# A change to a kernel

A Trainium2 kernel in raw Bass. Each change is traced through the code before it is run; then its result is given, and at the end why.

## The inputs

The reference program's inputs, by name, type and shape:

~~~text
L0_attn_hidden_states: float32 [4, 512, 512]
L0_attn_Wq: float32 [512, 2048]
L0_attn_Wk: float32 [512, 2048]
L0_attn_Wv: float32 [512, 2048]
L0_attn_Wo: float32 [2048, 512]
L0_attn_bo: float32 [512]
L0_ffn_gate_w: float32 [8, 512]
L0_ffn_gate_proj_w: float32 [8, 256, 512]
L0_ffn_up_proj_w: float32 [8, 256, 512]
L0_ffn_down_proj_w: float32 [8, 512, 256]
L0_c: float32 [4, 512]
L0_wmod: float32 [512, 3072]
L1_attn_W_in: float32 [1024, 512]
L1_attn_W_out: float32 [512, 1024]
L1_attn_A_theta: float32 [2, 512, 16]
L1_attn_B_real: float32 [2, 512, 16]
L1_attn_B_imag: float32 [2, 512, 16]
L1_attn_C_real: float32 [2, 512, 16]
L1_attn_C_imag: float32 [2, 512, 16]
L1_attn_norm_w: float32 [512]
L1_ffn_w_gate: float32 [512, 2048]
L1_ffn_w_up: float32 [512, 2048]
L1_ffn_w_down: float32 [2048, 512]
L1_c: float32 [4, 512]
L1_wmod: float32 [512, 3072]
~~~

## The kernel

This version passes the check below. Parts that the changes do not touch are left out, as marked.

~~~python
from contextlib import ExitStack
import concourse.bass as bass
from concourse import mybir
F32 = mybir.dt.float32
F32R = mybir.dt.float32r
BF16 = mybir.dt.bfloat16
I32 = mybir.dt.int32
U32 = mybir.dt.uint32
ALU = mybir.AluOpType
ACT = mybir.ActivationFunctionType
AX_X = mybir.AxisListType.X
P = 128
NB = 4
S = 512
H = 512
NT = S // P
NC = H // P
GA = 8
GE = 8
GD = 4
HD = 64
VW = 2 * HD + 2
# ... lines 23 to 26 left out
HI, LO = 0, 1
# ... lines 28 to 32 left out
BASE_B = NSA * GA
BASE_D = BASE_B + NSB * GE
def layernorms(stage, g, b):
    nxt = {"A": 1, "B": 2}.get(stage)
    if stage == "C":
        return (2, b + 2) if b < 2 else (3, b - 2)
    if isinstance(g, int) and g == 0 and b < 2:
        return {"A": 0, "B": 1, "D": 3}[stage], b + 2
    if nxt and isinstance(g, int) and g == 7 and b >= 2:
        return nxt, b - 2
    return None
# ... lines 44 to 54 stand in the diff
    if isinstance(g, int) and g == 0:
        return {"A": None, "B": ("A", GA - 1, 3), "C": ("B", GE - 1, 3), "D": None}[stage]
    return stage, g - 1, 3
def plan_ring():
    at, n = {("ln", 0, 0, 0): 0, ("ln", 0, 0, 1): 2, ("ln", 0, 1, 0): 4, ("ln", 0, 1, 1): 6}, 8
    for stage, groups in (("A", GA), ("B", GE), ("C", 1), ("D", GD)):
        for g in range(groups):
            for b in range(NB):
                tail, ln = tail_of(stage, g, b), layernorms(stage, g, b)
                parts = [("tail", *tail)] if tail else []
                if ln:
                    halves = [("ln", *ln, 0), ("ln", *ln, 1)]
                    parts = {"A": halves[:1] + parts + halves[1:], "B": halves[:1] + parts + halves[1:],
                             "C": parts + halves, "D": halves + parts}[stage]
                for part in parts:
                    at[part] = n
                    n += NT if part[0] == "tail" else NC // 2
                rt = routed(stage, g, b)
                if rt is not None:
                    at[("rt", rt)] = n
                    n += 1
    at[("tail", "D", GD - 1, 3)] = n
    return at
RING = plan_ring()
def ln_end(k, b):
    return RING[("ln", k, b, 1)] + NC // 2
# ... lines 81 to 84 left out
def ring_before(stage, g, b):
    tail = tail_of(stage, g, b)
# ... lines 87 to 108 left out
def build(nc, x_in, wa, wbe, wdn, winout, coef, cT, wmod0, wmod1, gwT, bo, norm_w, out, rows_d):
    with ExitStack() as ctx:
# ... lines 111 to 116 left out
        stage = sb("stage", [P, 2, 1024])
        tmp = sb("tmp", [P, 2, S])
        row = sb("row", [P, 2, H])
        xn = sb("xn", [P, NT, H])
        ident = sb("ident", [P, P])
# ... lines 122 to 124 left out
        kcoef = sb("kcoef", [P, 8])
        st6 = sb("st6", [P, NT, 6])
        mv = sb("mv", [P, NT, 2])
        ve = sb("ve", [P, NT])
        na = sb("na", [P, NT])
        rstd = sb("rstd", [P, NT])
# ... lines 131 to 142 left out
        def shared(makers):
            outs = []
            for maker in makers:
                with ExitStack() as part:
                    outs.append(maker(lambda name, shape, dt=F32: part.enter_context(
                        nc.sbuf_tensor(name, shape, dt))))
            return outs
# ... lines 150 to 156 stand in the diff
            return a("wm", [P, 4, NC * H]), a("cin", [P, 5, 8, DS])
        def over_a(a):
            return (a("kt", [P, 2, 2, 256], F32R), a("vt", [P, 2, 2, 2, VW], F32R), a("qt", [P, 2, 2, S], F32R),
                    a("ot", [P, 2, 2, S], F32R), a("kvb", [P, 2, 2, 2, P], F32R), a("rr", [P, 2, S]),
                    a("bor", [P, H]))
        def over_b(a):
            return (a("sg", [P, 2, S]), a("pr", [P, 2, S]), a("ab", [P, 2, 2, S], F32R),
                    a("Wd", [P, 2, 2, 512], F32R), a("crow", [P, 3, H]), a("sqj", [P, S], BF16),
# ... lines 165 to 167 left out
        ((wm, cin), (kt, vt, qt, ot, kvb, rr, bor), (sg, pr, ab, Wd, crow, sqj, ct),
         (hh, mx, fl, ad)) = shared([over_pro, over_a, over_b, over_d])
        hold3 = sb("hold3", [P, 9000])
        wkv = W1a[:, :].rearrange("p (s c n) -> p s c n", s=2, c=NC)
        wq = W1b[:, 0:2048].rearrange("p (s c n) -> p s c n", s=2, c=NC)
        wo = W1b[:, 2048:4096].rearrange("p (s c n) -> p s c n", s=2, c=2)
        gu = W2[:, :].rearrange("p (i s u c n) -> p i s u c n", i=2, s=2, u=2, c=NC)
        M = W1b[:, :].rearrange("p (s c n) -> p s c n", s=2, c=NC)
# ... lines 176 to 181 stand in the diff
        YB = [0, 1, 4, 5, 6, 7]
        x_in_s = [sem(f"x_loaded{b}") for b in range(NB)]
        small_loaded = sem("small_loaded")
        bo_loaded = sem("bo_loaded")
# ... lines 186 to 205 left out
        crow_full = [sem(f"crow_full{i}") for i in range(3)]
        ring_full = sem("ring_full")
        ring_read = sem("ring_read")
        ring_done = sem("ring_done")
# ... lines 210 to 212 left out
        pq_mul = sem("pq_mul")
        pq_sum = sem("pq_sum")
        pq_add = sem("pq_added")
# ... lines 216 to 235 left out
        m_loaded = [sem(f"m_loaded{i}") for i in range(4)]
        m_scaled = sem("m_scaled")
# ... lines 238 to 246 left out
        c_add = sem("c_x_added")
# ... lines 248 to 259 left out
        def _(sp):
# ... lines 261 to 269 left out
            def raw(n, j, src, size):
                if not (isinstance(n, int) and n < 2):
                    sp.wait_ge(split_done, n - 1)
                sp.dma_start(stage[:, j % 2, 0:size], src).then_inc(stage_full[j % 2], 16)
# ... lines 274 to 281 left out
            def pro():
# ... lines 283 to 293 left out
                sp.dma_start(rows_d.rearrange("k b n -> b k n"), prow[:, :, :]).then_inc(rows_stored, 16)
# ... lines 295 to 306 left out
            def m_load(n):
                if n >= 4:
                    sp.wait_ge(m_used, n - 3)
                else:
                    sp.wait_ge(pj_full, 6 * NB * GA)
                sp.dma_start(mstage[:, n % 4, :], winout[n % 8]).then_inc(m_loaded[n % 4], 16)
# ... lines 313 to 338 left out
            def store(b):
                sp.wait_ge(ring_done, RING[("tail", "D", GD - 1, b)] + NT)
# ... lines 341 to 348 left out
        def _(pe):
# ... lines 350 to 357 left out
            def ring_slot(n, par):
                if not (isinstance(n, int) and n < 2):
                    pe.wait_ge(ring_read, n - 1)
                return TAIL[par]
            def par_of(stage, g, b, t):
                base = RING[("tail", stage, g if isinstance(g, int) else 1, b)]
                return (base + t) % 2
            def ln_transposes(ln, half):
                if ln is None:
                    return
                k, b = ln
                if half == 0:
                    pe.wait_ge(xn_ready, ln_index(k, b) + 1)
                for i in range(2):
# ... lines 372 to 378 stand in the diff
            def router(b):
                n = RING[("rt", b)]
                need_h(1, b)
                pe.wait_ge(gw_ready, 1)
                o = ring_slot(n, n % 2)
                for t in range(NT):
                    for c in range(NC):
                        last = mm3(o[:, t * 8:(t + 1) * 8], hcol(c, b, t), lambda s, c=c: gw[:, s, c, :],
                                   c == 0, c == NC - 1)
                last.then_inc(ring_full, 1)
            def extras(stage_, g, b):
                rt = routed(stage_, g, b)
                if rt is not None:
                    router(rt)
            def pro():
                pe.wait_ge(silu_c, 1)
                cols, rows = COL_KIND, ROW_PART
                for n in range(12):
# ... lines 397 to 399 left out
                    if kind in cols:
                        k, sc = 2 * layer + cols[kind] // 2, cols[kind] % 2
                        o = bank[0 if k == 0 else 1]
                        for m in range(NC):
                            at = ((k % 4) * 2 + sc) * 16 + m * NB
                            for c in range(NC):
                                last = pe.matmul(o[:, at:at + NB], w[:, c, m * P:(m + 1) * P],
                                                 scT[:, layer, c, :], start=c == 0, stop=c == NC - 1)
                        last.then_inc(col_full, 1)
                    if (layer, kind) in rows:
# ... lines 410 to 412 left out
                        for c in range(NC):
                            last = pe.matmul(bank[6 + i % 2][0:NB, :], scT[:, layer, c, :], w[:, c, :],
                                             start=c == 0, stop=c == NC - 1)
                        last.then_inc(rowp_full, 1)
# ... lines 417 to 420 left out
            def tail_a(g, b, n0):
# ... lines 422 to 425 left out
                for t in range(NT):
                    o = ring_slot(n0 + t, par_of("A", g, b, t))
                    for c in range(2):
                        last = mm3(o[:, :], lambda h, c=c: ot[:, h, c, t * P:(t + 1) * P],
                                   lambda h, c=c: wo[:, h, c, :], c == 0, c == 1)
                    last.then_inc(ring_full, 1)
            def tails(stage_, g, b):
                tail = tail_of(stage_, g, b)
# ... lines 434 to 437 left out
            def step_a(g, b):
                s = g * NB + b
                first = isinstance(g, int) and g == 0
# ... lines 441 to 446 left out
                def accumulate(t):
# ... lines 448 to 450 left out
                    for pair in range(2):
                        last = mm3(bank[4][:, pair * VW:(pair + 1) * VW],
# ... lines 453 to 455 left out
                    last.then_inc(kvmm, 1)
                for t in range(NT):
                    if not (first and b == 0 and t < 2):
                        pe.wait_ge(pj_lo, s * 6 + (t - 1))
                    for c in range(NC):
                        last = mm3(bank[t % 2][:, :], hcol(c, b, t), lambda h, c=c: wkv[:, h, c, :],
                                   c == 0, c == NC - 1)
                    last.then_inc(pj_full, 1)
# ... lines 464 to 467 left out
                for pair in range(2):
                    pe.wait_ge(pj_lo, s * 6 + (3 + pair))
                    for c in range(NC):
                        last = mm3(bank[pair][:, :], lambda h, c=c: wq[:, h, c, pair * P:(pair + 1) * P],
                                   hrow(c, b), c == 0, c == NC - 1)
                    last.then_inc(pj_full, 1)
# ... lines 474 to 486 left out
            def tail_b(e, b, n0):
# ... lines 488 to 491 left out
                for t in range(NT):
                    o = ring_slot(n0 + t, par_of("B", e, b, t))
                    for i in range(2):
                        last = mm3(o[:, :], lambda h, i=i: ab[:, h, i, t * P:(t + 1) * P],
                                   lambda h, i=i: Wd[:, h, i, :], i == 0, i == 1)
                    last.then_inc(ring_full, 1)
            def step_b(e, b):
                s = e * NB + b
                first = isinstance(e, int) and e == 0
                if first:
                    need_h(1, b)
                for i in range(2):
                    if b == 0:
                        pe.wait_ge(split_done, e * NSB + (BASE_B + i + 1))
                    if first and b == 0:
                        pe.wait_ge(pj_lo, 6 * NB * GA)
                        pe.wait_ge(r_max, 2 * NB * GA)
                    else:
                        pe.wait_ge(b_p, s * 2 + (i - 1))
                    for u, o, full in ((0, bank[i], bg_full), (1, bank[4 + i], bu_full)):
                        for c in range(NC):
                            last = mm3(o[:, :], lambda h, c=c: gu[:, i, h, u, c, :], hrow(c, b),
                                       c == 0, c == NC - 1)
                        last.then_inc(full, 1)
# ... lines 516 to 520 left out
                if first:
                    for n in range(4 * b, 4 * b + 4):
                        half, ic = n // 8, n % 8
                        pe.wait_ge(m_scaled, n + 1)
                        if n == 0:
                            pe.wait_ge(o_lo, 2 * NB * GA)
                        if n == 8:
                            pe.wait_ge(m_lo, 2)
                        for j in range(2):
                            m = 2 * half + j
                            last = pe.matmul(bank[6 + j][:, :], mstage[:, n % 4, m * P:(m + 1) * P],
                                             mstage[:, n % 4, 512:1024], start=ic == 0, stop=ic == 7)
                        last.then_inc(m_used, 1)
            def step_c(b):
                need_h(2, b)
                if b == 0:
                    pe.wait_ge(m_lo, 4)
                    pe.wait_ge(b_p, 2 * NB * GE)
                tails("C", 0, b)
                for t in range(NT):
# ... lines 541 to 543 left out
                    for c in range(NC):
                        last = mm3(bank[YB[n % 6]][:, :], hcol(c, b, t), lambda h, c=c: M[:, h, c, :],
                                   c == 0, c == NC - 1)
                    last.then_inc(y_full, 1)
                for half in range(2):
                    ln_transposes(layernorms("C", 0, b), half)
            def tail_d(g, b, n0):
# ... lines 551 to 554 left out
                for t in range(NT):
                    o = ring_slot(n0 + t, par_of("D", g, b, t))
                    for r in range(4):
                        last = mm3(o[:, :], lambda h, r=r: ad[:, r, h, t * P:(t + 1) * P],
                                   lambda h, r=r: wdd[:, h, r, :], r == 0, r == 3)
                    last.then_inc(ring_full, 1)
            def step_d(g, b):
                s = g * NB + b
                first = isinstance(g, int) and g == 0
# ... lines 564 to 567 left out
                for r in range(4):
# ... lines 569 to 572 left out
                    for u, o, full in ((0, bank[r % 2], dg_full), (1, bank[4 + r % 2], du_full)):
                        for c in range(NC):
                            last = mm3(o[:, :], lambda h, c=c: gud[r // 2][:, r % 2, h, u, c, :], hrow(c, b),
                                       c == 0, c == NC - 1)
                        last.then_inc(full, 1)
                    if b == 0 and r in (1, 2):
                        ln_transposes(layernorms("D", g, b), r - 1)
                if b > 0:
                    ln_transposes(layernorms("D", g, b), 0)
                    ln_transposes(layernorms("D", g, b), 1)
                tails("D", g, b)
            def epi():
                tail_d(GD - 1, 3, RING[("tail", "D", GD - 1, 3)])
            walk(pe, pro, step_a, step_b, step_c, step_d, epi)
        @block.scalar
        def _(act):
            def load_row(stage_, g, b):
                kind = {"A": R_GA0, "B": R_GB0, "D": R_GB1}[stage_]
                if stage_ == "A" and isinstance(g, int) and g == 0:
                    if b == 0:
                        act.wait_ge(rows_stored, 16)
                    if b >= 2:
                        act.wait_ge(ring_read, RING[("tail", "A", 0, b - 2)] + NT)
                elif isinstance(g, int) and g == 0 and b < 2:
                    prev = {"B": ("A", GA - 1), "D": ("B", GE - 1)}[stage_]
                    act.wait_ge(ring_read, RING[("tail", *prev, b + 2)] + NT)
                elif b >= 2:
                    act.wait_ge(ring_read, ring_at(stage_, g, b - 2) + NT)
                elif isinstance(g, int):
                    act.wait_ge(ring_read, RING[("tail", stage_, g - 1, b + 2)] + NT)
                else:
                    act.wait_ge(ring_read, g * (NB * NT) + (RING[("tail", stage_, 0, b + 2)] - NB * NT + NT))
                act.dma_start(row[:, b % 2, :], rows_d[kind, b, :].partition_broadcast(P)) \
                    .then_inc(row_full[b % 2], 16)
            def wsplit(count, j, dst, size):
                act.wait_ge(stage_full[j % 2], count)
                act.activation(dst, stage[:, j % 2, 0:size], ACT.Copy).then_inc(split_hi, 1)
            def split_a(g, j):
                dst = (W1a[:, 0:1024], W1a[:, 1024:2048], W1b[:, 0:1024], W1b[:, 2048:3072])[j]
                wsplit(g * 32 + 16 * (j // 2 + 1), j, dst, 1024)
            def split_b(e, j):
                dst = (W2[:, 0:1024], W2[:, 2048:3072], Wd[:, HI, 0, :], Wd[:, HI, 1, :])[j]
                wsplit(e * 32 + (8 * BASE_B + 16 * (j // 2 + 1)), j, dst, (1024, 1024, 512, 512)[j])
            def split_d(g, j):
                w = (W1a, W1a, W1b, W1b)[j] if j < 4 else None
                dst = w[:, (j % 2) * 2048:(j % 2) * 2048 + 1024] if j < 4 else \
                    W2[:, (j - 4) * 1024:(j - 3) * 1024]
                wsplit(g * 48 + (8 * BASE_D + 16 * (j // 2 + 1)), j, dst, 1024)
            def ln_out(ln, half):
                if ln is None:
                    return
                k, b = ln
                n0 = RING[("ln", k, b, half)]
                if k < 2:
                    act.wait_ge(col_done, (2, 8)[k])
                if n0 > 0:
                    act.wait_ge(ring_read, n0)
                for i in range(2):
                    n, c = n0 + i, 2 * half + i
                    act.wait_ge(ring_full, n + 1)
                    if n >= 2:
                        act.wait_ge(ring_done, n - 1)
                    act.activation(tmp[:, n % 2, :], TAIL[n % 2][:, :], ACT.Identity,
                                   scale=modc[:, k, 1, c, b:b + 1], bias=modc[:, k, 0, c, b:b + 1]) \
                        .then_inc(ring_read, 1)
                    act.wait_ge(ring_read, n + 1)
# ... lines 639 to 643 left out
            def extras(stage_, g, b):
                rt = routed(stage_, g, b)
                if rt is not None:
# ... lines 647 to 661 left out
            def crows(which, b):
                if b > 0 and which < 2:
                    act.wait_ge(pq_sum, NT * b)
                elif b > 0:
# ... lines 666 to 676 stand in the diff
            def step_a(g, b):
                s = g * NB + b
                first = isinstance(g, int) and g == 0
                last = isinstance(g, int) and g == GA - 1
                load_row("A", g, b)
                for t in range(NT):
                    act.wait_ge(pj_full, s * 6 + (t + 1))
                    if not (first and b == 0 and t < 2):
                        act.wait_ge(kvmm, s * 4 + (t - 1))
                    act.activation(kt[:, t % 2, HI, :], bank[t % 2][:, 0:256], ACT.Relu)
                    act.activation(vt[:, t % 2, HI, :, 0:P],
                                   bank[t % 2][:, 256:512].rearrange("p (a n) -> p a n", a=2), ACT.Copy) \
                        .then_inc(pj_hi, 1)
                if b == 3 and not last:
                    split_a(g + 1, 0)
                    split_a(g + 1, 1)
                if tail_of("A", g, b):
                    out_hi(s, 0)
                    out_hi(s, 1)
                for pair in range(2):
                    act.wait_ge(pj_full, s * 6 + (5 + pair))
                    if pair == 0 and not (first and b == 0):
                        act.wait_ge(nn_full, s * 4)
                    act.activation(qt[:, HI, pair, :], bank[pair][:, :], ACT.Relu).then_inc(pj_hi, 1)
                ln = layernorms("A", g, b)
# ... lines 702 to 706 left out
                for lo in (0, HD):
                    q = slice(lo, lo + HD)
                    act.activation(kvb[q, HI, :, 0, q], kv[q, :, q], ACT.Copy)
                    ins = act.activation(kvb[q, HI, :, 1, q], kv[q, :, P:P + 1].to_broadcast([HD, 2, HD]), ACT.Copy)
                ins.then_inc(kvb_hi, 1)
                ln_out(ln, 1)
                if b == 3:
                    if last:
# ... lines 715 to 718 left out
                if b == 0 and not first:
                    act.wait_ge(ring_full, ring_before("A", g, b) + NT)
                    split_a(g, 3)
                extras("A", g, b)
            def step_b(e, b):
                s = e * NB + b
                first = isinstance(e, int) and e == 0
                load_row("B", e, b)
                if first and b == 0:
                    for pair in range(2):
                        out_hi(NB * GA, pair)
                    act.wait_ge(kvmm, NT * NB * GA)
                for i in range(2):
                    act.wait_ge(bg_full, s * 2 + (i + 1))
                    if not (first and b == 0):
                        act.wait_ge(b_p, s * 2 + (i - 1))
                    act.activation(sg[:, i, :], bank[i][:, :], ACT.Silu).then_inc(b_silu, 1)
# ... lines 736 to 742 stand in the diff
                    act.wait_ge(ring_full, ring_before("B", e, b) + NT)
                for i in range(2):
                    act.wait_ge(b_p, s * 2 + (i + 1))
                    act.activation(ab[:, HI, i, :], pr[:, i, :], ACT.Copy).then_inc(b_hi, 1)
# ... lines 747 to 750 left out
                extras("B", e, b)
                if first and b in (1, 3):
                    for j in range(2):
                        m = (b - 1) + j
# ... lines 755 to 761 stand in the diff
                    act.wait_ge(y_full, n + 1)
                    if t == 0 and b > 0:
                        act.wait_ge(y_read, NT * b)
                    if n > 0:
# ... lines 766 to 768 left out
                ln_out(layernorms("C", 0, b), 0)
                ln_out(layernorms("C", 0, b), 1)
# ... lines 771 to 774 left out
            def step_d(g, b):
                s = g * NB + b
                first = isinstance(g, int) and g == 0
                ln = layernorms("D", g, b)
                load_row("D", g, b)
                def absolute(r):
                    act.wait_ge(d_h, s * 4 + (r + 1))
                    if r == 0:
                        if ln:
                            act.wait_ge(ring_full, ln_end(*ln))
                        if not (first and b == 0):
# ... lines 786 to 791 left out
                for r in range(4):
                    act.wait_ge(dg_full, s * 4 + (r + 1))
                    if first and b == 0 and r == 0:
                        act.wait_ge(ring_done, RING[("tail", "B", GE - 1, 3)] + NT)
                    if not (first and b == 0):
# ... lines 797 to 810 left out
                if tail_of("D", g, b):
                    act.wait_ge(ring_full, ring_before("D", g, b) + NT)
                if first and b == 0:
                    act.wait_ge(c_add, NT * NB)
                for r in range(4):
# ... lines 816 to 821 stand in the diff
        @block.vector
        def _(dve):
            def link(ins, sem_, count):
# ... lines 825 to 830 left out
            def take(n, par, after_act=False):
                if after_act:
                    dve.wait_ge(ring_read, n)
                dve.wait_ge(ring_full, n + 1)
                if not (isinstance(n, int) and n < 2):
                    dve.wait_ge(ring_done, n - 1)
            def inv_sqrt():
                seq(dve.tensor_scalar(rstd[:, :].bitcast(I32), ve[:, :].bitcast(I32), -0.5, MAGIC,
                                      ALU.mult, ALU.add), "ln")
                for _ in range(3):
                    seq(dve.tensor_tensor(na[:, :], ve[:, :], rstd[:, :], ALU.mult), "ln")
                    seq(dve.scalar_tensor_tensor(out=na[:, :], in0=na[:, :], scalar=-0.5, in1=rstd[:, :],
                                                 op0=ALU.mult, op1=ALU.mult), "ln")
                    seq(dve.scalar_tensor_tensor(out=rstd[:, :], in0=na[:, :], scalar=1.5, in1=rstd[:, :],
                                                 op0=ALU.add, op1=ALU.mult), "ln")
            def ln_stats(k, b, tiles):
                if 0 in tiles:
                    if k == 0:
                        dve.wait_ge(x_in_s[b], 16)
                    elif k == 3:
                        dve.wait_ge(c_add, NT * (b + 1))
                    else:
                        prev = {1: ("A", GA - 1), 2: ("B", GE - 1)}[k]
                        dve.wait_ge(ring_done, RING[("tail", *prev, b)] + NT)
                for t in tiles:
                    last = dve.bn_stats(st6[:, t, :], x[:, b * NT + t, :])
                seq(last, "ln")
                for t in tiles:
                    last = dve.bn_aggr(mv[:, t, :], st6[:, t, :])
                seq(last, "ln")
            def ln_rstd():
                seq(dve.tensor_scalar(ve[:, :], mv[:, :, 1], EPS, None, ALU.add), "ln")
                inv_sqrt()
            def ln_apply(k, b):
# ... lines 865 to 888 stand in the diff
                dve.tensor_copy(tmp[:, n % 2, 0:NT * 8], TAIL[n % 2][:, 0:NT * 8]).then_inc(ring_read, 1)
                dve.wait_ge(ring_done, n + 1)
                seq(dve.tensor_reduce(m4[:, 0, :], lg[:, :, :], AX_X, ALU.max), "rt")
# ... lines 892 to 894 left out
                seq(dve.tensor_reduce(m4[:, 0, :], pe8[:, :, :], AX_X, ALU.add), "rt")
                seq(dve.reciprocal(m4[:, 1, :], m4[:, 0, :]), "rt")
                seq(dve.tensor_tensor(pe8[:, :, :], pe8[:, :, :], m4[:, 1, :].unsqueeze(2).to_broadcast([P, NT, 8]),
                                      ALU.mult), "rt")
# ... lines 899 to 904 left out
                seq(dve.tensor_tensor(m4[:, 0, :], v8[:, :, 0], v8[:, :, 1], ALU.add), "rt")
                seq(dve.reciprocal(m4[:, 1, :], m4[:, 0, :]), "rt")
                seq(dve.tensor_tensor(sel[:, 0, :, :], sel[:, 0, :, :], sel[:, 1, :, :], ALU.add), "rt")
                seq(dve.tensor_tensor(pe8[:, :, :], pe8[:, :, :], m4[:, 1, :].unsqueeze(2).to_broadcast([P, NT, 8]),
# ... lines 909 to 917 stand in the diff
            def pro():
                for e in range(8):
                    dve.memset(iota8[:, e:e + 1], float(e))
                dve.wait_ge(small_loaded, 32)
                for j, other in ((1, 3), (2, 4)):
                    seq(dve.scalar_tensor_tensor(out=cin[:, j, :, :], in0=cin[:, 0, :, :], scalar=0.0,
                                                 in1=cin[:, j, :, :], op0=ALU.mult, op1=ALU.add), "p")
                    seq(dve.tensor_tensor(cin[:, j, :, :], cin[:, j, :, :], cin[:, other, :, :], ALU.mult), "p")
                seq(dve.tensor_tensor(cin[:, 1, :, :], cin[:, 1, :, :], cin[:, 2, :, :], ALU.subtract), "p")
                seq(dve.tensor_reduce(kcoef[:, :], cin[:, 1, :, :], AX_X, ALU.add), "p")
# ... lines 928 to 930 left out
                def columns(n, k, sc):
# ... lines 932 to 934 left out
                    dve.tensor_scalar(modc[:, k, sc, :, :], src, float(sc), None, ALU.add).then_inc(col_done, 1)
# ... lines 936 to 941 left out
                def gate(v, dst, done=None):
                    seq(dve.tensor_scalar(ptmp[:, 1, :], v, 0.0, 2.0, ALU.is_ge, ALU.mult), "p")
# ... lines 944 to 981 left out
            def tail_evac(stage_, g, b, t):
                tail = tail_of(stage_, g, b) if stage_ != "end" else ("D", GD - 1, 3)
# ... lines 984 to 993 left out
                if ts == "B":
                    dve.scalar_tensor_tensor(out=tmp[:, par, :], in0=TAIL[par][:, :],
                                             scalar=rwe[:, tb * NT + t:tb * NT + t + 1], in1=row[:, tb % 2, :],
                                             op0=ALU.mult, op1=ALU.mult).then_inc(ring_read, 1)
                elif ts == "A" and isinstance(tg, int) and tg == GA - 1:
# ... lines 999 to 1002 left out
                    dve.tensor_tensor(tmp[:, par, :], tmp[:, par, :], row[:, tb % 2, :], ALU.mult) \
                        .then_inc(ring_read, 1)
                else:
                    dve.tensor_tensor(tmp[:, par, :], TAIL[par][:, :], row[:, tb % 2, :], ALU.mult) \
                        .then_inc(ring_read, 1)
# ... lines 1008 to 1019 left out
            def step_a(g, b):
# ... lines 1021 to 1048 left out
                for lo in (0, HD):
# ... lines 1050 to 1052 left out
                    last = dve.tensor_tensor(kvb[q, LO, :, 1, q], kv[q, :, P:P + 1].to_broadcast([HD, 2, HD]),
                                             kvb[q, HI, :, 1, q].bitcast(F32), ALU.subtract)
                last.then_inc(kvb_lo, 1)
# ... lines 1056 to 1068 left out
            def split_b(e, i):
# ... lines 1070 to 1072 left out
                dve.tensor_tensor(W2[:, i * 2048 + 1024:(i + 1) * 2048], stage[:, i, :],
                                  W2[:, i * 2048:i * 2048 + 1024].bitcast(F32), ALU.subtract) \
                    .then_inc(split_done, 1)
            def step_b(e, b):
                s = e * NB + b
                if isinstance(e, int) and e == 0 and b == 0:
                    invert(NB * GA, 1)
                    for part in (normalise, out_lo):
                        for pair in range(2):
                            part(NB * GA, pair)
                ln = layernorms("B", e, b)
                stats(ln, range(NT))
                for i in range(2):
# ... lines 1086 to 1089 left out
                    dve.tensor_tensor(pr[:, i, :], sg[:, i, :], bank[4 + i][:, :], ALU.mult).then_inc(b_p, 1)
                    if b == 3 and not (isinstance(e, int) and e == GE - 1):
                        split_b(e + 1, i)
                    if ln and i == 0:
# ... lines 1094 to 1104 stand in the diff
                        link(dve.tensor_copy(rwe[:, :], rw[:, :, bass.ds(e, 1)].rearrange("p t a -> p (t a)")),
                             rwe_done, e)
                for i in range(2):
                    dve.wait_ge(b_hi, s * 2 + (i + 1))
                    dve.tensor_tensor(ab[:, LO, i, :], pr[:, i, :], ab[:, HI, i, :].bitcast(F32),
                                      ALU.subtract).then_inc(b_lo, 1)
                late("B", e, b)
# ... lines 1112 to 1119 left out
            def step_c(b):
                for t in range(NT):
                    tail_evac("C", 0, b, t)
                ln = layernorms("C", 0, b)
# ... lines 1124 to 1126 left out
                seq(dve.tensor_scalar(ve[:, :], ssum[:, :], 1.0 / H, EPS_RMS, ALU.mult, ALU.add), "ln")
                inv_sqrt()
                dve.wait_ge(crow_full[2], 16 * (b + 1))
                for t in range(NT):
                    n = NT * b + t
                    if n >= 4:
                        dve.wait_ge(c_add, n - 3)
# ... lines 1134 to 1140 stand in the diff
                if ln and b == 0:
                    stats(ln, range(NT))
                    ln_apply(*ln)
                for r in range(4):
                    dve.wait_ge(du_full, s * 4 + (r + 1))
                    dve.wait_ge(d_silu, s * 4 + (r + 1))
                    dve.tensor_tensor(hh[:, r, :], hh[:, r, :], bank[4 + r % 2][:, :], ALU.mult).then_inc(d_h, 1)
# ... lines 1148 to 1195 left out
        def _(pool):
            def lo_part(dst, src, hi):
                return pool.tensor_tensor(dst, src, hi.bitcast(F32), ALU.subtract)
            def wsplit(n, j, lo, hi, size):
# ... lines 1200 to 1202 left out
                lo_part(lo, stage[:, j % 2, 0:size], hi).then_inc(split_done, 1)
# ... lines 1204 to 1210 left out
            def split_d(g, j):
# ... lines 1212 to 1215 left out
                else:
                    at = (j - 4) * 1024
                    wsplit(n, j, W2[:, 2048 + at:2048 + at + 1024], W2[:, at:at + 1024], 1024)
            def ln_out(ln, half):
                if ln is None:
                    return
                k, b = ln
                for i in range(2):
                    n, c = RING[("ln", k, b, half)] + i, 2 * half + i
# ... lines 1225 to 1237 stand in the diff
                    n = RING[("rt", rt)]
                    pool.wait_ge(ring_read, n + 1)
                    pool.tensor_copy(lg[:, :, :], tmp[:, n % 2, 0:NT * 8].rearrange("p (t e) -> p t e", t=NT)) \
                        .then_inc(ring_done, 1)
            def add_tail(tail, n0):
                ts, tg, tb = tail
                key = RING[("tail", ts, tg if isinstance(tg, int) else 1, tb)]
                for t in range(NT):
                    pool.wait_ge(ring_read, n0 + t + 1)
                    xt = x[:, tb * NT + t, :]
                    pool.tensor_tensor(xt, xt, tmp[:, (key + t) % 2, :], ALU.add).then_inc(ring_done, 1)
            def tails(stage_, g, b):
                tail = tail_of(stage_, g, b)
                if tail:
                    add_tail(tail, ring_before(stage_, g, b))
            def pro():
                pool.memset(ident[:, :], 0.0).then_inc(zeroed, 1)
                pool.wait_ge(zeroed, 1)
                pool.affine_select(out=ident[:, :], in_=ident[:, :], compare_op=ALU.not_equal, fill=1.0, base=0,
                                   pattern=[[-1, P]], channel_multiplier=1).then_inc(const_ready, 1)
                pool.dma_start(prow[:, R_R1, :], norm_w.partition_broadcast(NB)).then_inc(nw_loaded, 16)
# ... lines 1259 to 1271 left out
            def step_a(g, b):
                if b == 3 and not (isinstance(g, int) and g == GA - 1):
                    for j in range(3):
                        split_a(g + 1, j)
                ln = layernorms("A", g, b)
                ln_out(ln, 0)
                tails("A", g, b)
# ... lines 1279 to 1281 left out
                extras("A", g, b)
            def step_b(e, b):
                ln = layernorms("B", e, b)
                ln_out(ln, 0)
                tails("B", e, b)
                if b == 0:
# ... lines 1288 to 1294 stand in the diff
                ln = layernorms("C", 0, b)
                for t in range(NT):
                    n = NT * b + t
                    pool.wait_ge(y_read, n + 1)
                    xt = x[:, NT * b + t, :]
                    pool.tensor_tensor(xt, xt, yn[n % 4], ALU.add).then_inc(c_add, 1)
                ln_out(ln, 0)
# ... lines 1302 to 1308 stand in the diff
                    split_d(0, 2)
                    split_d(0, 3)
                if b == 3 and not (isinstance(g, int) and g == GD - 1):
                    for j in range(4):
                        split_d(g + 1, j)
                ln = layernorms("D", g, b)
# ... lines 1315 to 1323 left out
            def epi():
                add_tail(("D", GD - 1, 3), RING[("tail", "D", GD - 1, 3)])
# ... lines 1326 to 1367 left out
~~~

## The check

Each version is built for the chip and then run in the instruction-level simulator with its race detector on. The run must end, and the outputs must be finite and agree with the reference within bounds. A version can fail by a data race, a semaphore race, a deadlock, NaN or inf, wrong values, a read of memory that it has not written, or a refusal by the build. The simulator fills memory that was never written with NaN and refuses most reads of bytes that still belong to an earlier tile.

## Change 1, to the kernel above

~~~diff
--- before.py
+++ after.py
@@ -44,11 +44,11 @@
 def ln_index(k, b):
     return k * NB + b
 def routed(stage, g, b):
-    if stage == "A" and isinstance(g, int) and g == GA - 1 and b == 3:
-        return 0
-    if stage == "B" and isinstance(g, int) and g == 0 and b < 3:
-        return b + 1
-    return None
+    return b if stage == "B" and isinstance(g, int) and g == 0 else None
+def gated_in(stage, g, b):
+    if stage == "B" and isinstance(g, int) and g == GE - 1 and b >= 2:
+        return b - 2
+    return {1: 2, 3: 3}.get(b) if stage == "C" else None
 def tail_of(stage, g, b):
     if b > 0:
         return (stage, g, b - 1) if stage != "C" else None
@@ -150,7 +150,8 @@
         (W1a, mstage) = shared([lambda a: a("W1a", [P, 4096], F32R), lambda a: a("mstage", [P, 4, 1024])])
         hold1 = sb("hold1", [P, 4096])
         W1b = sb("W1b", [P, 4096], F32R)
-        (W2, (prow, ptmp)) = shared([lambda a: a("W2", [P, 4096], F32R),
+        (W2, xw, (prow, ptmp)) = shared([lambda a: a("W2", [P, 4096], F32R),
+                                     lambda a: a("xw", [P, 2, NT, H]),
                                      lambda a: (a("prow", [NB, 6, H]), a("ptmp", [NB, 2, H]))])
         hold2 = sb("hold2", [P, 4096])
         def over_pro(a):
@@ -176,6 +177,10 @@
         gud = [w[:, :].rearrange("p (r s u c n) -> p r s u c n", r=2, s=2, u=2, c=NC) for w in (W1a, W1b)]
         wdd = W2[:, :].rearrange("p (s r n) -> p s r n", s=2, r=4)
         yn = [ct[:, 0, :], ct[:, 1, :], sg[:, 0, :], sg[:, 1, :]]
+        def xn_of(k, b):
+            if k == 2 and b >= 2:
+                return xw[:, b - 2, :, :]
+            return xn
         ab4 = xn
         bank = [ctx.enter_context(nc.psum_tensor(f"bank{i}", [P, 512], F32)) for i in range(8)]
         TAIL = bank[2:4]
@@ -372,7 +377,7 @@
                     n, c = RING[("ln", k, b, half)] + i, 2 * half + i
                     o = ring_slot(n, n % 2)
                     for t in range(NT):
-                        last = pe.transpose(o[:, t * P:(t + 1) * P], xn[:, t, c * P:(c + 1) * P], ident[:, :])
+                        last = pe.transpose(o[:, t * P:(t + 1) * P], xn_of(k, b)[:, t, c * P:(c + 1) * P], ident[:, :])
                     last.then_inc(ring_full, 1)
             def need_h(k, b):
                 pe.wait_ge(ring_done, ln_end(k, b))
@@ -666,11 +671,13 @@
                     act.wait_ge(y_read, NT * b)
                 act.dma_start(crow[:, which, :], rows_d[R_P1 + which, b, :].partition_broadcast(P)) \
                     .then_inc(crow_full[which], 16)
-            def ln_c_rows(stage_, g, b):
-                ln = layernorms(stage_, g, b)
-                if ln and ln[0] == 2:
-                    crows(0, ln[1])
-                    crows(1, ln[1])
+            def gated_rows(stage_, g, b):
+                if stage_ == "B" and gated_in("B", g, b) is not None:
+                    crows(0, gated_in("B", g, b))
+                    crows(1, gated_in("B", g, b))
+                if stage_ == "C" and b in (0, 3):
+                    crows(0, 2 + b // 3)
+                    crows(1, 2 + b // 3)
             def out_hi(s, pair):
                 act.wait_ge(o_num, s * 2 + (pair - 1))
                 act.activation(ot[:, HI, pair, :], bank[6 + pair][:, :], ACT.Copy).then_inc(o_hi, 1)
@@ -736,7 +743,12 @@
                     if b == 3 and not (isinstance(e, int) and e == GE - 1):
                         act.wait_ge(bu_full, s * 2 + (i + 1))
                         split_b(e + 1, i)
-                ln_c_rows("B", e, b)
+                gated_rows("B", e, b)
+                if first:
+                    for n in range(4 * b, 4 * b + 4):
+                        act.wait_ge(m_loaded[n % 4], 16 * (n // 4 + 1))
+                        act.activation(mstage[:, n % 4, 512:1024], mstage[:, n % 4, 512:1024], ACT.Copy,
+                                       scale=kcoef[:, n % 8:n % 8 + 1]).then_inc(m_scaled, 1)
                 ln = layernorms("B", e, b)
                 ln_out(ln, 0)
                 if tail_of("B", e, b):
@@ -755,7 +767,7 @@
                         act.wait_ge(m_used, 8 * (m // 2 + 1))
                         act.activation(M[:, HI, m, :], bank[6 + j][:, :], ACT.Copy).then_inc(m_hi, 1)
             def step_c(b):
-                ln_c_rows("C", 0, b)
+                gated_rows("C", 0, b)
                 crows(2, b)
                 for t in range(NT):
                     n = NT * b + t
@@ -816,6 +828,8 @@
                     act.wait_ge(d_sp, s * NSP + (NSP - 3 + r))
                     act.activation(ad[:, r, HI, :], hh[:, r, :], ACT.Copy).then_inc(d_hi, 1)
                 if b == 0:
+                    if first:
+                        act.wait_ge(pq_add, NT * NB)
                     split_d(g, 4)
                     split_d(g, 5)
             walk(act, pro, step_a, step_b, step_c, step_d, lambda: None)
@@ -865,24 +879,22 @@
                 n = ln_index(k, b)
                 if n > 0:
                     dve.wait_ge(ring_full, ln_end((n - 1) // NB, (n - 1) % NB))
-                if k == 2 and b > 0:
-                    dve.wait_ge(pq_add, NT * b)
-                if k == 3 and b == 0:
-                    dve.wait_ge(pq_add, NT * NB)
-                for t in range(NT):
-                    last = dve.tensor_scalar(xn[:, t, :], x[:, b * NT + t, :], mv[:, t, 0:1], rstd[:, t:t + 1],
+                if (k, b) in ((2, 1), (3, 0)):
+                    dve.wait_ge(pq_add, NT * (b if b else 2))
+                for t in range(NT):
+                    last = dve.tensor_scalar(xn_of(k, b)[:, t, :], x[:, b * NT + t, :], mv[:, t, 0:1], rstd[:, t:t + 1],
                                              ALU.subtract, ALU.mult)
                 last.then_inc(xn_ready, 1)
-            def ln_gated(k, b):
-                if k == 2:
-                    dve.wait_ge(ring_full, ln_end(k, b))
-                    dve.wait_ge(crow_full[0], 16 * (b + 1))
-                    dve.wait_ge(crow_full[1], 16 * (b + 1))
-                    for t in range(NT):
-                        dve.tensor_tensor(xn[:, t, :], xn[:, t, :], crow[:, 0, :], ALU.mult).then_inc(pq_mul, 1)
-                    for t in range(NT):
-                        dve.wait_ge(pq_mul, NT * b + t + 1)
-                        dve.tensor_tensor(xn[:, t, :], xn[:, t, :], crow[:, 1, :], ALU.add).then_inc(pq_sum, 1)
+            def gated(b):
+                xg = xn_of(2, b)
+                dve.wait_ge(ring_full, ln_end(2, b))
+                dve.wait_ge(crow_full[0], 16 * (b + 1))
+                dve.wait_ge(crow_full[1], 16 * (b + 1))
+                for t in range(NT):
+                    dve.tensor_tensor(xg[:, t, :], xg[:, t, :], crow[:, 0, :], ALU.mult).then_inc(pq_mul, 1)
+                for t in range(NT):
+                    dve.wait_ge(pq_mul, NT * b + t + 1)
+                    dve.tensor_tensor(xg[:, t, :], xg[:, t, :], crow[:, 1, :], ALU.add).then_inc(pq_sum, 1)
             def router(b):
                 n = RING[("rt", b)]
                 take(n, n % 2, True)
@@ -909,9 +921,8 @@
                                       ALU.mult), "rt")
                 seq(dve.tensor_tensor(rw[:, b * NT:(b + 1) * NT, :], pe8[:, :, :], sel[:, 0, :, :], ALU.mult), "rt")
             def late(stage_, g, b):
-                ln = layernorms(stage_, g, b)
-                if ln:
-                    ln_gated(*ln)
+                if gated_in(stage_, g, b) is not None:
+                    gated(gated_in(stage_, g, b))
                 rt = routed(stage_, g, b)
                 if rt is not None:
                     router(rt)
@@ -1094,11 +1105,6 @@
                         ln_apply(*ln)
                 for t in range(NT):
                     tail_evac("B", e, b, t)
-                if isinstance(e, int) and e == 0:
-                    for n in range(4 * b, 4 * b + 4):
-                        dve.wait_ge(m_loaded[n % 4], 16 * (n // 4 + 1))
-                        dve.tensor_scalar(mstage[:, n % 4, 512:1024], mstage[:, n % 4, 512:1024],
-                                          kcoef[:, n % 8:n % 8 + 1], None, ALU.mult).then_inc(m_scaled, 1)
                 if b == 0:
                     if not (isinstance(e, int) and e == 0):
                         dve.wait_ge(ring_read, ring_before("B", e, b) + NT)
@@ -1134,7 +1140,8 @@
                     dve.scalar_tensor_tensor(out=yn[n % 4], in0=bank[YB[n % 6]][:, :],
                                              scalar=rstd[:, t:t + 1], in1=crow[:, 2, :], op0=ALU.mult,
                                              op1=ALU.mult).then_inc(y_read, 1)
-                ln_gated(*ln)
+                if gated_in("C", 0, b) is not None:
+                    gated(gated_in("C", 0, b))
             def step_d(g, b):
                 s = g * NB + b
                 ln = layernorms("D", g, b)
@@ -1225,13 +1232,12 @@
                     pool.wait_ge(h_hi, ln_index(k, b) * NC + c + 1)
                     hs = slice(b * S, (b + 1) * S)
                     lo_part(hT[:, LO, c, hs], tmp[:, n % 2, :], hT[:, HI, c, hs]).then_inc(ring_done, 1)
-            def gated_add(ln):
-                if ln and ln[0] == 2:
-                    b = ln[1]
+            def gated_add(b):
+                if b is not None:
                     for t in range(NT):
                         pool.wait_ge(pq_sum, NT * b + t + 1)
                         xt = x[:, b * NT + t, :]
-                        pool.tensor_tensor(xt, xt, xn[:, t, :], ALU.add).then_inc(pq_add, 1)
+                        pool.tensor_tensor(xt, xt, xn_of(2, b)[:, t, :], ALU.add).then_inc(pq_add, 1)
             def extras(stage_, g, b):
                 rt = routed(stage_, g, b)
                 if rt is not None:
@@ -1288,7 +1294,7 @@
                     split_b(e, 2)
                     split_b(e, 3)
                 ln_out(ln, 1)
-                gated_add(ln)
+                gated_add(gated_in("B", e, b))
                 extras("B", e, b)
             def step_c(b):
                 tails("C", 0, b)
@@ -1302,7 +1308,7 @@
                 ln_out(ln, 1)
                 if b < 2:
                     split_d(0, b)
-                gated_add(ln)
+                gated_add(gated_in("C", 0, b))
             def step_d(g, b):
                 s = g * NB + b
                 if isinstance(g, int) and g == 0 and b == 0:
~~~

### Trace

**Step 1. The hunks in order.**
- `routed`: every router moves to stage B, group 0, step b. The new `gated_in` gives (B,7,2)→0, (B,7,3)→1, C1→2, C3→3. `plan_ring` reads `routed`, so ring numbers shift.
- `xw` [P,2,NT,H] joins the space of `W2`/`prow`, and `xn_of` selects it for ln (2,2) and (2,3).
- PE transposes read `xn_of(k, b)`.
- `gated_rows` replaces `ln_c_rows` (`crow`, `crow_full`, `pq_sum`).
- The `mstage` scaling moves from DVE to ACT (`m_loaded`, `kcoef`, `m_scaled`).
- ACT gains a `pq_add` wait of 16 before `split_d(g, 4)` in D0.
- `ln_apply` waits on `pq_add` only for (2,1) and (3,0); `gated(b)` replaces `ln_gated`.
- `late`, step_c and Pool's `gated_add` follow `gated_in`.

**Step 2. `xw` over `W2`.** `xw` takes 2·4·512·4 = 16384 bytes per partition, equal to `W2`, so the slot does not grow. Could ln (2,2) in C0 overwrite weights that PE still reads? The `gu` matmuls of (B,7,3) end in `bg_full`/`bu_full`; DVE multiplies `bank[4 + i]` for `b_p` in that step, before its step C. The exact waits of that product are in left-out lines, but ACT's `bg_full` wait and the product's need of both banks point the same way. At the other end, ACT's write of `W2` by `split_d(0,4)` waits for `pq_add` 16, after Pool's last read of `xw`. Pool's own halves come after its `gated_add` in program order, and behind ACT's by `split_hi`. `gated` waits `ring_full` at `ln_end(2, b)`, so the transposes have read `xw` before it is changed in place.

**Step 3. Reuse of `xn`.** (2,1) writes `xn` in (B,7,3) after `pq_add` 4, which is `gated_add(0)` in (B,7,2). (3,0) writes it in C2 after `pq_add` 8, which is `gated_add(1)` in (B,7,3). (2,2) and (2,3) have separate halves of `xw`. The dropped waits are covered.

**Step 4. `crow` and ACT scaling.** `crows(0, b)` waits `pq_sum` 4b: C0 loads b=2 after 8 (from `gated(1)`), C3 loads b=3 after 12 (from `gated(2)` in C1). Each precedes its `gated`. For `mstage`, ACT waits `m_loaded[n % 4]` at 16·(n//4+1), and PE waits `m_scaled` n+1. SP's reload waits `m_used` n−3, which PE supplies in the previous step, so no cycle shows. A per-partition scale on a Copy activation is a form the Trainium skill's ScalarE page allows (a [128,1] pointer operand).

**Step 5. `x` of block 3.** Pool now does `gated_add(3)` after the `c_add` of C3. Does `ln_stats(3, 3)`, waiting only `c_add` 16, read `x` too early? It runs in D0 step 1. ACT waits `pq_add` 16 at the end of D0 step 0, before its step 1 SiLUs, and DVE's products there wait `d_silu`. The place of stats within step 1 is left out; for b=0 alone it stands first. So this stays possible but unproven.

**Step 6. Ring numbers by hand.** Start n=8. A0 ends at 28; groups A1 to A6 add 16 each, giving 124. A7: steps end 128, 132, 140, 148, and no router now follows.

B0: step 0 has half 148, tail 150, half 154, rt0 at 156, ending 157. Step 1 has 157, tail (B,0,0) 159, half 163, rt1 165, ending 166. Step 2: tail (B,0,1) 166, rt2 170, ending 171. Step 3: tail (B,0,2) 171, rt3 175, ending 176.

B1: tail (B,0,3) 176, (B,1,0) 180, (B,1,1) 184. B2: step 0 has (B,1,3) at 192, so (B,1,2), taken in B1 step 3, is 188.

Before the change rt0 stood at 148 and nothing followed step 3's tail. Then (B,0,2) was 172, (B,0,3) 176 and (B,1,2) 188. The new rt3 therefore falls between tail (B,0,2) and tail (B,0,3), and the distance from (B,0,2) to (B,1,2) becomes 17 instead of 16.

**Step 7. Who assumes 16?** `load_row` for a loop-variable g and b<2 says `act.wait_ge(ring_read, g * (NB * NT) + (RING[("tail", stage_, 0, b + 2)] - NB * NT + NT))`. It extrapolates from group 0. For e=2, b=0 that is 32+171−16+4 = 191. Tail (B,1,2) occupies ring 188 to 191, so its fourth read raises `ring_read` to 192. Before the change the sum was 32+172−16+4 = 192, exact. For e=1 the value 175 is still right, and for b=1 the base 176 gives 196, which is right. For every loop trip from e=2 up, b=0 is short by one. An integer e uses the exact `RING[("tail", stage_, g - 1, b + 2)]`. Group B does run with a loop variable, as `bass.ds(e, 1)` and the `isinstance` tests show, though `walk` itself is left out.

**Step 8. Does another wait cover the missing count?** The DMA writes `row[:, 0, :]`. The reader is DVE's evacuation of tail tb=2, t=3, using `in1=row[:, tb % 2, :]`, which is also `row[:, 0, :]`.

In step (1,3) ACT waits `ring_full` at `ring_before + NT`, which shows PE finished the tile, not that DVE read it. Its later `b_p` waits name increments that DVE issues before `tail_evac`. Its `split_b` waits stage DMAs that hang on earlier `split_done`, also before the evacuations. `b_lo` comes after the evacuations, but no printed ACT line of this step waits for it; lines 747 to 750 are left out. So after `ring_read` 191 the row DMA may run while DVE reads the fourth tile. Nothing printed orders them.

**Step 9. Routers themselves.** `router(b)` needs h(1,b), which step_b already awaits. `rw` for block b is now written at the end of B0 step b, while its tail is evacuated one step later. The group-0 copy into `rwe` is in left-out lines, so whether it fits cannot be settled.

**Step 10. Forecast.** The off-by-one in `load_row` is concrete: the DMA into `row` against the DVE read of the same half, from trip e=2. It needs no rare schedule for a detector that follows ordering. The `rwe` copy and block 3 `x` remain unproven. A data race on `row` is expected.

Verdict before the run: it fails with a data race (chance of passing: 8 in 100).

### Result

The version failed with a data race.

~~~text
RaceCondition: Single-core race (core 0)
WRITE(row) without proper synchronization with prior op READ(row) which is DVE instruction #1263, but this WRITE is only synchronized with DVE instructions through #1262. The current op is SDMA packets on HWDGE queue of Activation (qActDynamicHW) engines 0,1,2,3,4,5,6,7,8,9,10,11,12,13,14,15 (#44 on engine 0).
Prior Instruction I-9965 : DVE TensorScalarPtr wait:S[ring_done]>=R[DVE_tmp_9951] out=[dt.float32@tmp_set+512:[[1024, 128], [1, 512]]] in=[dt.float32@bank3_set:[[512, 128], [1, 512]], dt.float32@rwe_set+11:[[16, 128], [1, 1]], dt.float32@row_set:[[1024, 128], [1, 512]]] op0=AluOpType.mult reverse0=False op1=AluOpType.mult reverse1=False apply_transpose=False is_tensor_scalar_addr=False is_scalar_tensor_tensor=True is_tensor_tensor_scan=False negate_second_output=False  update:S[ring_read]++1
Current Instruction I-7134 : ACT DMACopy wait:S[ring_read]>=R[Activation_tmp_7131] out=[dt.float32@row_set:[[1024, 128], [1, 512]]] in=[dt.float32@rows_d_set+2048:[[0, 128], [1, 512]]] queue=qActDynamicHW mode=Copy oob_is_err=True cce_op=AluOpType.bypass single_packet=False ant_dge_precooked=True  update:S[row_full0]+=16
~~~

## Trying a fix

Step 7 found it: `ring_read` one short for b=0. DVE #1263 reads `rwe_set+11` (tb=2, t=3) and `row_set`; the DMA I-7134, covered only through #1262, overwrites that half. The base must be group 1, past rt3, in `load_row`, the only printed group-0 extrapolation.

~~~diff
--- before.py
+++ after.py
@@ -607,5 +607,5 @@
                     act.wait_ge(ring_read, RING[("tail", stage_, g - 1, b + 2)] + NT)
                 else:
-                    act.wait_ge(ring_read, g * (NB * NT) + (RING[("tail", stage_, 0, b + 2)] - NB * NT + NT))
+                    act.wait_ge(ring_read, g * (NB * NT) + (RING[("tail", stage_, 1, b + 2)] - 2 * NB * NT + NT))
                 act.dma_start(row[:, b % 2, :], rows_d[kind, b, :].partition_broadcast(P)) \
                     .then_inc(row_full[b % 2], 16)
~~~

For stage B, b=0 the wait becomes 16g + 160: 192 at trip 2, as needed. Trip 1 waits 176 instead of 175, one count more, supplied by router 3's copy in the preceding step without this row load, so no cycle appears. Stages A and D and b=1 keep their values. The remaining risk is the block 3 `x` read by `ln_stats(3, 3)`, whose place is left out, and other late stages the first race hid. Chance of passing: 77 in 100.

The patched version failed with a data race.

~~~text
RaceCondition: Single-core race (core 0)
READ(x) without proper synchronization with prior op WRITE(x) which is Pool instruction #386, but this READ is only synchronized with Pool instructions through #382.
Prior Instruction I-11923 :  PL TensorTensor wait:S[pq_sum]>=9 out=[dt.float32@x_set+4096:[[8192, 128], [1, 512]]] in=[dt.float32@x_set+4096:[[8192, 128], [1, 512]], dt.float32@xw_set:[[4096, 128], [1, 512]]] op=AluOpType.add  update:S[pq_added]++1
Current Instruction I-11931 :  PL TensorTensor wait:S[c_y_read]>=9 out=[dt.float32@x_set+4096:[[8192, 128], [1, 512]]] in=[dt.float32@x_set+4096:[[8192, 128], [1, 512]], dt.float32@ct_set:[[1024, 128], [1, 512]]] op=AluOpType.add  update:S[c_x_added]++1
~~~

### A second try, on top of the first

The `row` race is gone; a second fault that it hid shows. I-11923 is `gated_add(2)` in C1, tile 0 of block 2 (`x_set+4096`, Pool #386). I-11931 is C2's `c_add` on that tile. It waits only `y_read` 9, which covers Pool through #382. Before change 1 block 2 was added in C0, and DVE awaited `pq_add` 12 in C1; `ln_apply` lost that wait. Pool must await `pq_add` 12 itself, beside the read. Two more orders on `x` may have slipped in the same way. C3 now runs `gated_add(3)` right after `c_add` 13 to 16, yet `pq_sum` 13 to 16 rests on no wait beyond `c_add` 12. `ln_stats(3, 3)` awaits `c_add` 16, no longer block 3's last writer: it needs `pq_add` 16, unless ACT's wait for it already gives that order.

~~~diff
--- before.py
+++ after.py
@@ -864,4 +864,6 @@
                     elif k == 3:
                         dve.wait_ge(c_add, NT * (b + 1))
+                        if b == 3:
+                            dve.wait_ge(pq_add, NT * NB)
                     else:
                         prev = {1: ("A", GA - 1), 2: ("B", GE - 1)}[k]
@@ -1235,4 +1237,6 @@
             def gated_add(b):
                 if b is not None:
+                    if b == 3:
+                        pool.wait_ge(c_add, NT * NB)
                     for t in range(NT):
                         pool.wait_ge(pq_sum, NT * b + t + 1)
@@ -1303,4 +1307,6 @@
                     n = NT * b + t
                     pool.wait_ge(y_read, n + 1)
+                    if b == 2 and t == 0:
+                        pool.wait_ge(pq_add, NT * 3)
                     xt = x[:, NT * b + t, :]
                     pool.tensor_tensor(xt, xt, yn[n % 4], ALU.add).then_inc(c_add, 1)
~~~

Each Pool wait names a full count that Pool has already issued, so neither can form a cycle, and later increments follow the wait. DVE's wait for `pq_add` 16 needs only its own `gated(3)` from C3, which precedes D0. The three places order every moved addition on `x`. What remains is stage D over the shared space of `crow`, whose layout is left out, and the final numbers; neither shows a printed fault. Chance of passing: 80 in 100.

The patched version passed the check.

The patched version passed, on no chip. Group 1's base and Pool's `pq_add` 12 each end a printed race; both cure, keeping change 1, with trip 1's row load one count later. The `c_add` 16 and DVE `pq_add` 16 waits were never tested alone; `ln_stats(3, 3)`'s place is left out. Of `pq_add` 16, "needs only its own `gated(3)`" is false: Pool's `gated_add(3)` raises it. "Right after" skips two `ln_out` calls. In them ACT's second pair waits for `ring_done` counts that Pool raises after `c_add` 16, and Pool waits for `h_hi` before it goes on, so the `c_add` 16 wait may repeat an order already there; the lines that raise `h_hi` are left out.

## Why change 1 failed

A wait must count the last read before overwriting; that comes from the message and the code. In the passing kernel every router stood before tail (B,0,2), the base for b=0, so the extrapolation was exact; change 1 put router 3 after it. A chip has the same hazard: the skill's architecture page says engines run in parallel unless a semaphore orders them. Whether the DMA actually overtakes the read there is not run.

The second rule is that a wait removed for one buffer may also have ordered another. The `pq_add` waits in `ln_apply` guarded `xn`, and through DVE's later `y_read` they also ordered Pool's two adds on one tile of `x`. The simulator's detector does not take Pool's program order for that order. The skill's GPSIMD page describes the stale read where a different Q7 core wrote; this pair covers the same partitions, so that hazard is not shown for it.

The trace in hindsight. The forecast was right for the version as changed. Steps 6 and 7 decided it and hold. Step 8 named the exact pair; its claim that nothing else orders it rested partly on left-out lines 747 to 750, and the message settles that.

The trace missed the second race. Step 3 called the dropped waits covered after weighing only `xn`; for the adds on `x` of block 2 they were not. Step 5 came close, but asked only about block 3 and DVE. Its doubt over `ln_stats(3, 3)` was never tested, since no run had the other waits without the added `pq_add` 16. Step 9's `rwe` doubt rested on left-out lines; the patched version passed with that copy in place.

To carry over. When a change inserts or moves entries in a numbered ring, recompute every wait that extrapolates a loop trip from one group's position, and compare it with the true last read for an early trip and each block. When it drops or moves a wait, list every buffer that the wait ordered, also through other engines, and not only the one it was written for.
